# A change to a kernel

A Trainium2 kernel in raw Bass. Each change is traced through the code before it is run; then its result is given, and at the end why.

## The inputs

From the reference program:

~~~python
kernel_name = 'mk_conv_seq_d4_conv_nchw192_r4_7481a6'
~~~

The reference program's inputs, by name, type and shape:

~~~text
x: float32 [16, 48, 16, 16]
L0_conv_en_g: float32 [48]
L0_conv_en_b: float32 [48]
L0_conv_n1_g: float32 [6, 48]
L0_conv_n1_b: float32 [6, 48]
L0_conv_qkv_w: float32 [6, 144, 48]
L0_conv_qkv_b: float32 [6, 144]
L0_conv_proj_w: float32 [6, 48, 48]
L0_conv_proj_b: float32 [6, 48]
L0_conv_rpb: float32 [6, 225, 6]
L0_conv_n2_g: float32 [6, 48]
L0_conv_n2_b: float32 [6, 48]
L0_conv_fc1_w: float32 [6, 192, 48]
L0_conv_fc1_b: float32 [6, 192]
L0_conv_fc2_w: float32 [6, 48, 192]
L0_conv_fc2_b: float32 [6, 48]
L0_conv_fn_g: float32 [48]
L0_conv_fn_b: float32 [48]
L0_conv_conv_w: float32 [48, 48, 3, 3]
L1_conv_norm1_g: float32 [48]
L1_conv_norm1_b: float32 [48]
L1_conv_w_sed: float32 [16, 48, 48]
L1_conv_proj_w: float32 [48, 48]
L1_conv_proj_b: float32 [48]
L1_conv_norm2_g: float32 [48]
L1_conv_norm2_b: float32 [48]
L1_conv_fc1_w: float32 [48, 192]
L1_conv_fc1_b: float32 [192]
L1_conv_fc2_w: float32 [192, 48]
L1_conv_fc2_b: float32 [48]
L2_conv_w1: float32 [12, 48]
L2_conv_gamma: float32 [12]
L2_conv_beta: float32 [12]
L2_conv_running_mean: float32 [12]
L2_conv_running_var: float32 [12]
L2_conv_w2: float32 [432, 12]
L2_conv_b2: float32 [432]
L2_conv_bias: float32 [48]
L3_conv_W_in: float32 [96, 48]
L3_conv_W_dw: float32 [96, 1, 3, 3]
L3_conv_b_dw: float32 [96]
L3_conv_W_xd: float32 [16, 96]
L3_conv_W_w: float32 [1152, 16]
L3_conv_W_l: float32 [384, 16]
L3_conv_W_u: float32 [384, 16]
L3_conv_W_d: float32 [384, 16]
L3_conv_w_m: float32 [4]
L3_conv_grn_gamma: float32 [96]
L3_conv_grn_beta: float32 [96]
L3_conv_ln_w: float32 [96]
L3_conv_ln_b: float32 [96]
L3_conv_W_out: float32 [48, 96]
~~~

## The kernel

This version passes the check below. Parts that the changes do not touch are left out, as marked.

~~~python
import numpy as np
from contextlib import ExitStack
import concourse.bass as bass
from concourse import mybir
from concourse.alu_op_type import AluOpType as ALU
F32 = mybir.dt.float32
BF16 = mybir.dt.bfloat16
ACT = mybir.ActivationFunctionType
AX = mybir.AxisListType
B, C, IMG = 16, 48, 16
HEADS, HD, BLOCKS, MLP = 6, 8, 6, 192
N = 64
# ... lines 13 to 15 left out
FIN_BANK, CONV_BANK, BACK_BANK = (0, 1, 2, 3, 2, 3, 2, 3), (0, 1, 4, 5), (6, 2, 7, 3)
SLOTS = BLOCKS * CHUNKS
TILES = 4
SC = HEADS * N
HP = HEADS // 2
VW = 2 * HD
VO = SC // HD + HEADS
PADW = IMG + 2
# ... lines 24 to 27 left out
WIN = 113
KA = C + 1
# ... lines 30 to 33 left out
V_PROJ, V_PB, V_PCM, V_F1A, V_F1B, V_F2A, V_F2B, V_GA, V_GC, V_FB, V_YB = (int(n) for n in np.cumsum(
# ... lines 35 to 38 left out
Q_XD, Q_OUT, Q_ONE, Q_IND, Q_BDW, Q_LN, Q_GRN, Q_WM, Q_MASK = (int(n) for n in np.cumsum(
# ... lines 40 to 42 left out
U_W1, U_W2, U_BN, U_B2, U_BIAS = (int(n) for n in np.cumsum([0, 64, 4 * 112, 4, 4]))
L2_COLS = U_BIAS + 1
M_MEAN, M_VAR, M_GM, M_OUT, M_ALL = (int(n) for n in np.cumsum([0, 1, 1, 1, 2]))
A_YQ, A_LN, A_GUESS, A_SUM, A_OUT = 0, 3, 4, 5, 11
# ... lines 47 to 52 stand in the diff
    pass
def build(nc, x_tok, wpack, rpb_raw, mask_in, ident_in, ident2_in, en_in, fn_in,
          conv_in, sed_in, sign_in, l1_in, l2_in,
          front_in, taps_in, gates_in, l3_in, spread_in, out):
    with ExitStack() as ctx:
# ... lines 58 to 77 left out
        a2 = sb("a2", [64 + C, 8, PADW, PADW])
# ... lines 79 to 83 left out
        l2w = sb("l2w", [128, L2_COLS])
        neg_half8 = sb("neg_half8", [128, 16])
# ... lines 86 to 89 left out
        ypad = l01("ypad", [64 + C, B, PADW, PADW])
        conv_w = l01("conv_w", [64 + C, 6, 64])
        signs = l01("signs", [128, 288])
        l1w = l01("l1w", [128, L1_COLS])
# ... lines 94 to 107 left out
        for s in range(2):
# ... lines 109 to 122 left out
            t.g1, t.g2 = l0(f"ga{s}", [128, 2, 256]), l0(f"gb{s}", [128, 256])
# ... lines 124 to 130 left out
        g1 = l1("hid1", [128, 2, 3, 512])
        z2, xs2 = l1("z2", [128, 32, 64]), l1("xs2", [128, 4, 512])
# ... lines 133 to 135 left out
        st1 = l1("st1", [128, 4, 4, 8])
        pmean = l1("pmean", [128, 5])
        pooled = l1("pooled", [64 + C, 8])
        t2 = l1("t2", [64, 8])
        wt2 = l1("wt2", [64 + C, 4, 8])
        y2 = l1("y2", [128, 8, 256])
        x2 = l1("x2", [64 + C, 8, IMG, PADW])
        l1("above_sums", [128, 2560])
        a3 = [l1(f"a3{i}", [64 + C, 8, PADW, PADW]) for i in range(2)]
# ... lines 145 to 185 left out
        ld_sed, sed_ready, ld_late, conv_ready, late_set = (sem(n) for n in (
# ... lines 187 to 189 left out
        var_ready, rstd_ready, norm_ready, zT_done, xs_ready, bias_added = (sem(n) for n in (
            "var_ready", "rstd_ready", "norm_ready", "zT_done", "xs_ready", "bias_added"))
        dve_step, sed_done, h_ready, proj1_done, fc1_done, g1_ready, fc2_done, yb_ready, y2_ready = (sem(n) for n in (
            "dve_step", "sed_done", "h_ready", "proj1_done", "fc1_done", "g1_ready", "fc2_done", "yb_ready", "y2_ready"))
        pb_ready, pooled_ready, t_done, t_ready, wt_done, wt_ready, bn_ready, a_begun, a_ready = (sem(n) for n in (
            "pb_ready", "pooled_ready", "t_done", "t_ready", "wt_done", "wt_ready", "bn_ready", "a_begun", "a_ready"))
        ld_gates = sem("ld_gates")
        maps_copied = sems("maps_copied", 2)
# ... lines 198 to 224 left out
        B8 = [t[:, i, :] for t in (*sc_bank, hid_bank, y_bank, z_bank) for i in range(t.shape[1])]
# ... lines 226 to 232 left out
        def _(sp):
# ... lines 234 to 241 left out
            for dst, src in ((ident2[:], ident2_in), (fn_gb[:], fn_in), (perms[:], ident_in[:, 1:3])):
                sp.dma_start(dst, src).then_inc(ld_const, 16)
# ... lines 244 to 252 left out
            for dst, src in ((conv_w[:], conv_in), (l1w[:], l1_in), (l2w[:], l2_in), (front_w[:], front_in),
                             (taps_w[:], taps_in), (l3w[:], l3_in), (spread[:], spread_in)):
                sp.dma_start(dst, src).then_inc(ld_late, 16)
# ... lines 256 to 268 left out
        def _(pool):
# ... lines 270 to 277 left out
            def rstd_e(g):
                lo, hi = EMBED[g]
                pool.wait_ge(emb, 4 * g + 4)
                pool.tensor_tensor(ste[:, 2, TILES * lo:TILES * hi], ste[:, 1, TILES * lo:TILES * hi], neg_half[:, 0:TILES * (hi - lo)],
                                   ALU.pow).then_inc(emb_rstd, 1)
            def set_values():
# ... lines 284 to 286 left out
                for s, t in enumerate(st):
# ... lines 288 to 297 left out
            def rstd_a(n):
                if live(n):
                    pool.wait_ge(var1, n + 1)
                    pool.tensor_tensor(st[n % 2].sta[:, 1], st[n % 2].sta[:, 0], neg_half[:, 0:TILES], ALU.pow).then_inc(rstd1, 1)
            def rstd_b(n):
                if live(n):
                    pool.wait_ge(var2, n + 1)
                    pool.tensor_tensor(st[n % 2].stb[:, 1], st[n % 2].stb[:, 0], neg_half[:, 0:TILES], ALU.pow).then_inc(rstd2, 1)
            def add_b2(n):
                if live(n):
# ... lines 308 to 311 left out
                    b2 = weights(n)[:, W_B2:W_B2 + C].unsqueeze(1).to_broadcast([128, TILES, C])
                    pool.tensor_tensor(x, x, b2, ALU.add).then_inc(b2_added, 1)
            def rstd_f(c):
                pool.wait_ge(varf, c + 1)
                pool.tensor_tensor(stf[:, 1], stf[:, 0], neg_half[:, 0:TILES], ALU.pow).then_inc(rstdf, 1)
# ... lines 317 to 335 left out
            pool.wait_ge(y_dve, CHUNKS)
            pool.wait_ge(ld_late, 16 * 7)
            pool.memset(neg_half8[:], -0.5).then_inc(late_set, 1)
            pool.memset(half8[:], 0.5).then_inc(late_set, 1)
# ... lines 340 to 350 stand in the diff
                pool.wait_ge(norm_ready, e + 1)
                pool.tensor_tensor(chunk(xc1, e), chunk(xc1, e), l1w[:, V_PB:V_PB + C].unsqueeze(1).to_broadcast([128, 8, C]),
                                   ALU.add).then_inc(bias_added, 1)
            bn = [l2w[0:64, U_BN + k:U_BN + k + 1] for k in range(4)]
            for n, op in enumerate((
                    lambda: pool.tensor_scalar(bn[3], bn[3], EPS, None, ALU.add),
                    lambda: pool.tensor_tensor(bn[3], bn[3], neg_half8[0:64, 0:1], ALU.pow),
                    lambda: pool.tensor_tensor(bn[0], bn[0], bn[3], ALU.mult),
                    lambda: pool.tensor_tensor(bn[2], bn[2], bn[0], ALU.mult),
                    lambda: pool.tensor_tensor(bn[1], bn[1], bn[2], ALU.subtract),
                    lambda: pool.tensor_scalar(bn[0], bn[0], 1.0 / 256, None, ALU.mult))):
                if n:
                    pool.wait_ge(bn_ready, n)
# ... lines 364 to 381 stand in the diff
                pool.wait_ge(tail_act[hb], A_SUM + 6)
                pool.tensor_tensor(gxs[hb][:, 1, 0:6], gxs[hb][:, 0, 0:6], half8[:, 0:6], ALU.pow).then_inc(tail_pool[hb], 1)
            def accumulate(dst, src, done):
                pool.dma_start(dst, src, accum_op=ALU.add).then_inc(done, 16)
            def magnitudes(u):
                for k in range(2):
                    for h, (lo, hi) in enumerate(PIECES):
# ... lines 389 to 408 left out
        def _(dve):
# ... lines 410 to 412 left out
            def wide(ap, n):
                return ap.unsqueeze(2).to_broadcast([128, n, C])
# ... lines 415 to 427 left out
            def embed_finish(g):
# ... lines 429 to 434 left out
                dve.tensor_tensor(x, x, en_gb[:, 0].unsqueeze(1).to_broadcast([128, n, C]), ALU.mult).then_inc(emb_done, 1)
                dve.wait_ge(emb_done, 4 * g + 2)
                dve.tensor_tensor(x, x, en_gb[:, 1].unsqueeze(1).to_broadcast([128, n, C]), ALU.add).then_inc(emb_done, 1)
# ... lines 438 to 441 left out
            def centre(b):
# ... lines 443 to 446 left out
                dve.scalar_tensor_tensor(w, wmean[:].unsqueeze(2).to_broadcast([128, 6, C]), -1.0 / C, w,
# ... lines 448 to 462 left out
            def normal_a(n):
# ... lines 464 to 473 left out
                for half in range(2):
                    rows = slice(64 * half, 64 * half + 64)
# ... lines 476 to 481 left out
            def take_k(n):
                if live(n):
# ... lines 484 to 486 left out
                    dve.tensor_tensor(st[n % 2].k[:], hid_bank[0:120, 1, 0:256].unsqueeze(1).to_broadcast([120, 3, 256]),
                                      fn_gb[:, 2:5].unsqueeze(2).to_broadcast([120, 3, 256]), ALU.mult).then_inc(k_ready, 1)
            def take_v(n):
# ... lines 490 to 495 left out
                for b in range(2):
                    src = y_ps[64 * b:64 * b + 64, 0:4 * C].rearrange("p (q h c) -> p q h c", q=4, h=HP)
# ... lines 498 to 520 left out
            def divide(n):
# ... lines 522 to 528 left out
                dve.tensor_tensor(t.on[:, :, 0:C].rearrange("p q (h c) -> p q h c", c=HD),
                                  o[:, :, 0:C].rearrange("p q (h c) -> p q h c", c=HD),
                                  t.rd[:].unsqueeze(3).to_broadcast([128, 4, HEADS, HD]), ALU.mult).then_inc(on_ready, 1)
# ... lines 532 to 589 left out
            def fill(c):
                dve.wait_ge(pe_fin, c + 1)
                src = B8[FIN_BANK[c]][64:64 + C, 0:256].rearrange("p (b y x) -> p b y x", b=2, x=IMG)
                for s in range(2):
                    dst = ypad[64 * s:64 * s + C, 2 * c:2 * c + 2, 9 - s:17 - s, 1:1 + IMG]
# ... lines 595 to 614 left out
            for k in range(SLOTS + 6):
# ... lines 616 to 657 left out
                if 42 <= k < 50:
# ... lines 659 to 662 left out
                    dve.tensor_tensor(sw, sw, signs[:, ks].unsqueeze(2).to_broadcast([128, 36, 16]), ALU.mult).then_inc(sed_ready, 1)
# ... lines 664 to 689 left out
            def b8(ap):
                return ap.unsqueeze(2).to_broadcast([128, 8, C])
            def variance_1(e):
                step(dve.tensor_tensor(chunk(sq1, e), chunk(xc1, e), chunk(xc1, e), ALU.mult))
                step(dve.tensor_reduce(st1[:, e, 1], chunk(sq1, e), AX.X, ALU.add))
                dve.tensor_scalar(st1[:, e, 2], st1[:, e, 1], 1.0 / C, EPS, ALU.mult, ALU.add).then_inc(var_ready, 1)
            def first_norm(e):
                dve.wait_ge(back_done, e + 1)
                tokens = B8[BACK_BANK[e]][:].rearrange("p (t c) -> p t c", c=64)[:, :, 0:C]
                step(dve.tensor_reduce(st1[:, e, 0], tokens, AX.X, ALU.add))
                step(dve.scalar_tensor_tensor(chunk(xc1, e), b8(st1[:, e, 0]), -1.0 / C, tokens, ALU.mult, ALU.add))
                variance_1(e)
            def first_normal(e):
                dve.wait_ge(rstd_ready, e + 1)
                rstd = st1[:, e, 3].rearrange("p (i h) -> p i h", h=2).unsqueeze(3).to_broadcast([128, 4, 2, C])
                dve.tensor_tensor(z1[:, e].rearrange("p h (i c) -> p i h c", c=C), chunk(xc1, e).rearrange("p (i h) c -> p i h c", h=2),
                                  rstd, ALU.mult).then_inc(norm_ready, 1)
            def add_projected(e):
                dve.wait_ge(proj1_done, e + 1)
# ... lines 709 to 716 stand in the diff
                dve.tensor_copy(y2[:, 2 * e:2 * e + 2, :].rearrange("p b k -> p (b k)"), B8[CONV_BANK[e]][:]).then_inc(dve_maps, 1)
            take_map(1)
            for e in range(2):
                first_norm(e)
                first_normal(e)
            w = l1w[:, V_PROJ:V_PCM].rearrange("p (g c) -> p g c", c=C)
            step(dve.tensor_reduce(pmean[:], w, AX.X, ALU.add))
            dve.scalar_tensor_tensor(w, pmean[:].unsqueeze(2).to_broadcast([128, 5, C]), -1.0 / C, w, ALU.mult, ALU.add).then_inc(pb_ready, 1)
            dve.wait_ge(pb_ready, 1)
            step(dve.tensor_scalar(minus[:], ident[:], -1.0, None, ALU.mult))
            step(dve.tensor_tensor(taps_w[:], taps_w[:], front_w[:].unsqueeze(1).to_broadcast([64 + C, 6, DIN]), ALU.mult))
# ... lines 728 to 733 left out
            for g in (4, 5):
                cols = graw[:, g * 4 * DIN:(g + 1) * 4 * DIN].rearrange("p (d c) -> p d c", d=4)
                step(dve.tensor_tensor(cols, cols, l3w[:, Q_WM:Q_WM + 4].unsqueeze(2).to_broadcast([128, 4, DIN]), ALU.mult))
            step(dve.tensor_copy(gpart[0][:], graw[:]))
            step(dve.scalar_tensor_tensor(graw[:], gpart[0][:], l3w[:, Q_MASK:Q_MASK + 1], graw[:], ALU.mult, ALU.add))
            step(dve.tensor_copy(gpart[1][:], graw[:]))
# ... lines 740 to 773 stand in the diff
                dve.tensor_copy(xb[32:64, c, :], B8[PX_BANK[c]][32:64, :]).then_inc(xb_mid, 1)
            def first_magnitudes():
                for g in range(G):
                    cols = slice(512 * g, 512 * (g + 1))
# ... lines 778 to 796 left out
            def unit(u):
# ... lines 798 to 801 left out
                for i in range(6):
# ... lines 803 to 806 left out
                    dst = by_step((xd if d else ysum[hb])[:, 512 * g:512 * (g + 1)]) if i % 2 else states(g)
                    dve.tensor_tensor(dst, by_step(B8[3 + i % 3][:]), seen(hb, d, g), ALU.mult).then_inc(lud_taken, 1)
# ... lines 809 to 814 left out
                if u == 0:
                    dve.wait_ge(late_set, 10)
# ... lines 817 to 909 left out
        def _(act):
            def affine_a(n):
# ... lines 912 to 920 left out
                act.activation(t.xa[0:WIN], y_ps[0:WIN, 0:256], ACT.Identity, scale=w[0:WIN, W_GB:W_GB + 1],
                               bias=w[0:WIN, W_GB + 1:W_GB + 2]).then_inc(xa_ready, 1)
            def affine_b(n):
                if live(n):
# ... lines 925 to 929 left out
                    act.activation(t.xb[0:WIN], y_ps[0:WIN, 0:256], ACT.Identity, scale=w[0:WIN, W_GB + 2:W_GB + 3],
                                   bias=w[0:WIN, W_GB + 3:W_GB + 4]).then_inc(xb_in, 1)
            def take_q(n):
                if live(n):
# ... lines 934 to 936 left out
                    act.activation(st[n % 2].q[:], hid_bank[0:120, 0, 0:256], ACT.Copy, scale=HD ** -0.5).then_inc(q_ready, 1)
# ... lines 938 to 942 left out
            def take_PT(n, u):
                if live(n):
# ... lines 945 to 947 left out
                    act.activation(st[n % 2].pt[:, u::2].rearrange("p v h n -> p v (h n)"), sc_bank[u][:, :, 0:SC],
                                   ACT.Copy).then_inc(pt_ready[u], 1)
            def gelu_a(n):
                if live(n):
# ... lines 952 to 955 left out
                    act.activation(t.g1[:], hid_bank[:, :, 0:256], ACT.Gelu).then_inc(g1_made, 1)
            def gelu_b(n):
                if live(n):
# ... lines 959 to 962 left out
                    act.activation(t.g2[:], z_ps[:, 0:256], ACT.Gelu).then_inc(g2_made, 1)
            def fill(c):
                act.wait_ge(pe_fin, c + 1)
                src = B8[FIN_BANK[c]][0:C, 0:256].rearrange("p (b y x) -> p b y x", b=2, x=IMG)
                for s in range(2):
                    dst = ypad[64 * s:64 * s + C, 2 * c:2 * c + 2, 1 - s:9 - s, 1:1 + IMG]
                    op = act.activation(dst, src, ACT.Identity, scale=fn_gb[0:C, 0:1], bias=fn_gb[0:C, 1:2])
                op.then_inc(y_act, 1)
            def table_high(b):
                cols = slice(T_OFF[b], T_OFF[b] + SC * (1 + b % 2))
                act.wait_ge(ld_rpb[b], 16)
                act.activation(bias_hm[0:64, cols], rpb_sb[:, cols], ACT.Copy).then_inc(hi_done, 1)
            def table_middle(b):
# ... lines 976 to 978 left out
                act.activation(bias_hm[64:128, T_OFF[b]:T_OFF[b] + w], rest, ACT.Copy)
                for u in range(1 + b % 2):
                    op = act.activation(bias_lm[0:64, L_OFF[b] + w * u:L_OFF[b] + w * (u + 1)], rest, ACT.Copy)
# ... lines 982 to 1007 left out
            def take_map(e):
                act.wait_ge(conv_done, e + 1)
                act.activation(y2[:, 2 * e:2 * e + 2, :].rearrange("p b k -> p (b k)"), B8[CONV_BANK[e]][:], ACT.Copy).then_inc(act_maps, 1)
# ... lines 1011 to 1019 left out
            for e in range(4):
                act.wait_ge(zT_done, e + 1)
                for tiles, cols, col in ((slice(0, 4), slice(0, 256), V_GA), (slice(4, 6), slice(256, 384), V_GA + 2)):
                    act.activation(windows(tiles, e), B8[CONV_BANK[e]][:, cols].rearrange("p (y i x) -> p y i x", y=16, x=4), ACT.Identity,
                                   scale=l1w[:, col:col + 1], bias=l1w[:, col + 1:col + 2]).then_inc(xs_ready, 1)
# ... lines 1025 to 1027 left out
            for e in range(4):
                y = y2[0:64 + C, 2 * e:2 * e + 2, :].rearrange("p b k -> p (b k)")
                act.activation(y, y, ACT.Identity, bias=l1w[0:64 + C, V_YB:V_YB + 1]).then_inc(y2_ready, 1)
            by_row = hs[:].rearrange("p j (y i x) -> p j i y x", i=4, x=4)
            for b in range(3):
                act.wait_ge(sed_done, b + 1)
                for part in range(2):
                    if b < 2:
                        rows, dst = (slice(0, 96), by_row[0:96, 0, 2 * b:2 * b + 2]) if part == 0 else (slice(96, 128), by_row[64:96, 1, 2 * b:2 * b + 2])
# ... lines 1037 to 1060 stand in the diff
                    act.wait_ge(gate_done[k], 3 * u + g + 1)
                    if u == 1 and k and g == 0:
                        act.wait_ge(first_added, 6)
                    if u > 1 and k and g % 2 == 0:
                        act.wait_ge(sum_ready[g // 2], 32 * (u - 1))
# ... lines 1066 to 1068 left out
                    else:
                        act.activation(gate[u % 2][:, k, cols], B8[k][:], ACT.Copy).then_inc(gate_taken[k], 1)
            def first_guess(u):
                for h, (lo, hi) in enumerate(PIECES):
# ... lines 1073 to 1078 left out
                    act.activation(guess[:, lo:hi], gsum[u % 2][:, lo:hi], ACT.Ln, bias=gate_eps[:]).then_inc(guess_ready, 1)
                for h, (lo, hi) in enumerate(PIECES):
                    act.wait_ge(guess_ready, 4 * u + h + 1)
                    act.activation(guess[:, lo:hi], guess[:, lo:hi], ACT.Exp, scale=-1.0).then_inc(guess_ready, 1)
            def take_x3(m):
                hb, g = m // 3, m % 3
                act.wait_ge(x3_done, m + 1)
                cols = slice(512 * g, 512 * (g + 1))
                straight = x3[:, hb, cols].rearrange("p (x y b) -> p b y x", y=16, b=2)
                crossed = x3t[:, hb, cols].rearrange("p (y x b) -> p b y x", x=16, b=2)
                for dst in (straight, crossed):
                    act.activation(dst, B8[X3_BANK[m]][:].rearrange("p (b y x) -> p b y x", b=2, x=16), ACT.Identity,
                                   bias=l3w[:, Q_BDW + g:Q_BDW + g + 1]).then_inc(x3_ready, 1)
            def round_px(c):
                act.wait_ge(px_done, c + 1)
                act.activation(xb[:, c, :], B8[PX_BANK[c]][:], ACT.Copy).then_inc(px_hi, 1)
            def middle_px(c):
                act.wait_ge(px_rest, c + 1)
                act.activation(xb[32:64, c, :], B8[PX_BANK[c]][32:64, :], ACT.Copy).then_inc(xb_mid, 1)
            def low_px(c):
                act.wait_ge(px_last, c + 1)
                act.activation(xb[96:128, c, :], B8[PX_BANK[c]][96:128, :], ACT.Copy).then_inc(xb_low, 1)
            def split_px(cs):
                for take in (round_px, middle_px, low_px):
# ... lines 1103 to 1116 stand in the diff
            for g in range(G):
                take_gates(0, g)
            first_guess(0)
            def tail(hb, stages):
# ... lines 1121 to 1126 left out
                if 1 in stages:
                    r = mag[hb][:, 0:512]
                    act.wait_ge(tail_pe[hb], M_VAR + 1)
                    act.activation(r, B8[TAIL_BANK[hb] + 1][:], ACT.Ln, scale=1.0 / DIN, bias=fold[:, 9:10]).then_inc(tail_act[hb], 1)
                    act.wait_ge(tail_act[hb], A_LN + 1)
                    act.activation(r, r, ACT.Exp, scale=-0.5).then_inc(tail_act[hb], 1)
                if 2 in stages:
                    for g in range(G):
                        cols = slice(512 * g, 512 * (g + 1))
                        act.wait_ge(tail_dve[hb], D_YN + g + 1)
                        for b in range(2):
                            j = 2 * g + b
                            act.activation(yc[:, 512 * g + 256 * b:512 * g + 256 * b + 256], yqs[hb][:, cols].rearrange("p (q b) -> p b q", b=2)[:, b],
                                           ACT.Square, scale=l3w[:, Q_LN + g:Q_LN + g + 1], bias=l3w[:, Q_LN + G + g:Q_LN + G + g + 1],
                                           accum_out=gxs[hb][:, 0, j:j + 1]).then_inc(tail_act[hb], 1)
                if 3 in stages:
                    act.wait_ge(tail_dve[hb], D_V2 + 6)
                    for q in range(2):
                        act.wait_ge(tail_pe[hb], M_OUT + q + 1)
                        act.activation(ob[hb][:, q], B8[TAIL_BANK[hb] + q][0:64 + C, :], ACT.Copy).then_inc(tail_act[hb], 1)
            for u in range(1, 8):
# ... lines 1148 to 1153 left out
                if u == 1:
                    take_x3(3)
                    take_x3(4)
                if u == 2:
                    take_x3(5)
# ... lines 1159 to 1165 left out
        def _(pe):
# ... lines 1167 to 1183 left out
            def project_qk(n):
# ... lines 1185 to 1192 left out
                for part, col in enumerate((W_Q, W_K)):
                    op = pe.matmul(hid_bank[0:120, part, 0:256], w[0:WIN, col:col + 120], t.xa[0:WIN, :], start=True, stop=True)
# ... lines 1195 to 1207 left out
            def bias(n, u):
# ... lines 1209 to 1217 left out
                for r in range(2):
                    for part in range(2):
                        if shifted(n):
                            off = (T_OFF[b], L_OFF[b] + 768 * u)[part] + SC * r
                            rhs = (bias_hm, bias_lm)[part][:, off:off + SC]
                            dst = sc_bank[u][:, r, 0:SC]
                        else:
                            off = (T_OFF[b], L_OFF[b])[part] + 192 * r
                            rhs = (bias_hm, bias_lm)[part][:, off:off + 192].unsqueeze(1).to_broadcast([128, 2, 192])
                            dst = sc_bank[u][:, r, 0:SC].rearrange("p (v c) -> p v c", v=2)
                        pe.matmul(dst, ident2[:], rhs, start=(part == 0), stop=(part == 1))
            def scores(n):
# ... lines 1230 to 1234 left out
                for v in range(2):
                    for b in range(2):
                        for r in range(2):
                            for u in range(2):
                                rows, cols = slice(64 * r + 32 * u, 64 * r + 32 * u + 24), slice(128 * v + 64 * b, 128 * v + 64 * b + 64)
# ... lines 1240 to 1271 left out
            def values_T(n):
# ... lines 1273 to 1277 left out
                for v in range(2):
# ... lines 1279 to 1282 left out
                    else:
                        dst = cols[:, :, 0:4:3]
# ... lines 1285 to 1315 left out
            def fc1_a(n):
# ... lines 1317 to 1324 left out
                for u in range(2):
                    rows = slice(64 * u, 64 * u + KA)
                    op = pe.matmul(hid_bank[:, u, 0:256], weights(n)[rows, W_1A:W_1A + 128], st[n % 2].xb[rows, :], start=True, stop=True)
                op.then_inc(pe_f1a, 1)
            def fc2(n):
# ... lines 1330 to 1334 left out
                for b in range(2):
                    pe.matmul(z_ps[:, 96 * b:96 * b + 96], t.g2[:, 128 * b:128 * b + 128], w[:, W_2B:W_2B + 96], start=True, stop=True,
                              skip_group_check=True)
                    for u in range(2):
                        col = 96 * b + C * u
# ... lines 1340 to 1377 left out
            for k in range(SLOTS + 4):
# ... lines 1379 to 1385 left out
                bias(k - 1, 0)
                bias(k - 1, 1)
# ... lines 1388 to 1415 left out
            for e in range(4):
                bank = B8[CONV_BANK[e]]
                pe.wait_ge(norm_ready, e + 1)
# ... lines 1419 to 1423 left out
                op.then_inc(zT_done, 1)
            pe.wait_ge(xs_ready, 8)
# ... lines 1426 to 1434 left out
            for e in range(4):
                dst = B8[4 + e][:, 0:8 * C].rearrange("p (i h c) -> p i h c", h=2, c=C)
                for h in range(2):
                    for j in range(2):
                        op = pe.matmul(dst[:, 2 * j:2 * j + 2, h], hs[:, j, tokens_of(e, h)], l1w[0:96, V_PROJ + 96 * j:V_PROJ + 96 * j + 96],
                                       start=True, stop=True)
                op.then_inc(proj1_done, 1)
            for e in range(4):
                for i in range(4):
# ... lines 1444 to 1485 stand in the diff
                for i in range(4):
                    op = pe.matmul(B8[bk][32 * i:32 * i + 32, :], gw[:, q, u % 4, cols], xb[:, 4 * hb + i, :], start=True, stop=True)
                op.then_inc(done, 1)
            def gates(u, groups=range(G)):
# ... lines 1490 to 1503 left out
            def conv3(*ms):
                for m in ms:
                    hb = m // 3
                    for h in range(2):
                        pe.wait_ge(maps_copied[h], 4 * hb + 4)
# ... lines 1509 to 1512 left out
                for part in range(2):
                    for kx in range(3):
                        for order in (ms, ) if part else [(m,) for m in ms]:
                            for i in range(4):
                                for m in order:
                                    hb, g = m // 3, m % 3
                                    j = 4 * (i % 2) + 2 * hb
                                    if part == 0:
                                        rows, ky, tap = slice(0, 64 + C), 0, kx
                                    elif m == ms[0]:
                                        rows, ky, tap = slice(0, C), 2, 3 + kx
                                    else:
                                        rows, ky, tap = slice(64, 64 + C), 1, 3 + kx
                                    op = pe.matmul(B8[X3_BANK[m]][32 * i:32 * i + 32, :], taps_w[rows, tap, 32 * g:32 * g + 32],
                                                   a3[i // 2][rows, j:j + 2, ky:ky + 16, kx:kx + 16],
# ... lines 1528 to 1530 left out
            def project_px(cs):
# ... lines 1532 to 1538 left out
                for g in range(G):
                    for c in cs:
                        rows = slice(32 * (c % 4), 32 * (c % 4) + 32)
                        op = pe.matmul(B8[PX_BANK[c]][:], l3w[rows, Q_XD + 128 * g:Q_XD + 128 * (g + 1)],
                                       x3[rows, c // 4, 512 * g:512 * (g + 1)], start=(g == 0), stop=(g == G - 1))
# ... lines 1544 to 1563 left out
            def tail(hb, stages):
# ... lines 1565 to 1586 left out
                if 3 in stages:
                    for q in range(2):
                        for g in range(G):
                            pe.wait_ge(tail_dve[hb], D_V2 + 2 * g + 2)
                            col = Q_OUT + 112 * (2 * g + q)
                            op = pe.matmul(B8[TAIL_BANK[hb] + q][0:112, :], l3w[:, col:col + 112], ysum[hb][:, 512 * g:512 * (g + 1)],
# ... lines 1593 to 1598 stand in the diff
            for u in range(8):
                in_gates(u)
                if u == 0:
                    gates(1, (0,))
# ... lines 1603 to 1659 left out
def pack_l0(qkv_w, qkv_b, proj_w, proj_b, n1_g, n1_b, n2_g, n2_b, fc1_w, fc1_b, fc2_w, fc2_b):
    wp = np.zeros((BLOCKS, 128, W_COLS), np.float32)
    for l in range(BLOCKS):
        w = wp[l]
        for u in range(2):
            ch, one = slice(64 * u, 64 * u + C), 64 * u + C
            for h in range(HEADS):
                for part, col in enumerate((W_Q, W_K)):
                    src, dst = slice(C * part + HD * h, C * part + HD * h + HD), slice(col + 64 * (h // 3) + 32 * u + HD * (h % 3), col + 64 * (h // 3) + 32 * u + HD * (h % 3) + HD)
                    w[ch, dst], w[one, dst] = qkv_w[l][src].T, qkv_b[l][src]
            dst = slice(W_V + C * u, W_V + C * u + C)
            w[ch, dst], w[one, dst] = qkv_w[l][96:144].T, qkv_b[l][96:144]
            w[ch, W_1A:W_1A + 128], w[one, W_1A:W_1A + 128] = fc1_w[l][0:128].T, fc1_b[l][0:128]
            dst = slice(W_1B + 64 * u, W_1B + 64 * u + 64)
            w[ch, dst], w[one, dst] = fc1_w[l][128:192].T, fc1_b[l][128:192]
            dst = slice(W_PROJ + C * u, W_PROJ + C * u + C)
            w[ch, dst], w[one, dst] = proj_w[l].T, proj_b[l]
            w[64 * u:64 * u + 64, W_2B + C * u:W_2B + C * u + C] = fc2_w[l][:, 128:192].T
            for j, a in enumerate((n1_g, n1_b, n2_g, n2_b)):
# ... lines 1679 to 1683 left out
def sedenion_signs():
    def conj(x):
        return x if len(x) == 1 else np.concatenate([conj(x[:len(x) // 2]), -x[len(x) // 2:]])
    def mult(a, b):
# ... lines 1688 to 1690 left out
        a1, a2, b1, b2 = a[:h], a[h:], b[:h], b[h:]
# ... lines 1692 to 1694 left out
def late_arrays(inp):
# ... lines 1696 to 1702 left out
    rows = np.arange(128)
# ... lines 1704 to 1758 left out
        rows = slice(32 * i, 32 * i + 32)
# ... lines 1760 to 1781 left out
    bias, mask = bias_layout(l0["rpb"])
# ... lines 1783 to 1820 left out
~~~

## The check

Each version is built for the chip and then run in the instruction-level simulator with its race detector on. The run must end, and the outputs must be finite and agree with the reference within bounds. A version can fail by a data race, a semaphore race, a deadlock, NaN or inf, wrong values, a read of memory that it has not written, or a refusal by the build. The simulator fills memory that was never written with NaN and refuses most reads of bytes that still belong to an earlier tile.

## Change 1, to the kernel above

~~~diff
--- before.py
+++ after.py
@@ -47,6 +47,8 @@
 D_YC, D_YN, D_V2, D_ALL = (int(n) for n in np.cumsum([0, 3, 3, 6]))
 X3_BANK = (3, 6, 7, 6, 7, 6)
 TAIL_BANK = (6, 0)
+PAIR_ORDER = (0, 2, 1, 3)
+POOL_BANK = (0, 2, 1, 0)
 PX_BANK = (4, 5, 6, 7, 6, 7, 6, 7)
 Y_ADDED = [16 * (2 * u + 1 - u // 4) for u in range(7)]
 class Step:
@@ -340,11 +342,11 @@
             pool.memset(gate_eps[:], GATE_EPS).then_inc(late_set, 1)
             pool.memset(z2[:, :, C:64], 0.0).then_inc(late_set, 1)
             pool.wait_ge(late_set, 4)
-            def rstd_1(k, e):
-                pool.wait_ge(var_ready, 4 * k + e + 1)
+            def rstd_1(e):
+                pool.wait_ge(var_ready, e + 1)
                 pool.tensor_tensor(st1[:, e, 3], st1[:, e, 2], neg_half8[:, 0:8], ALU.pow).then_inc(rstd_ready, 1)
             for e in range(4):
-                rstd_1(0, e)
+                rstd_1(e)
             pool.tensor_tensor(l1w[:, V_YB:V_YB + 1], l1w[:, V_YB:V_YB + 1], l1w[:, V_YB + 1:V_YB + 2], ALU.add).then_inc(yb_ready, 1)
             pool.wait_ge(pb_ready, 1)
             for e in range(4):
@@ -364,18 +366,26 @@
                 op().then_inc(bn_ready, 1)
             for t in (x2, a2, *a3):
                 pool.memset(t[:], 0.0).then_inc(late_set, 1)
-            for e in range(4):
-                rstd_1(1, e)
+            for k in range(4):
+                pool.wait_ge(var_ready, 4 + k + 1)
+                pool.tensor_tensor(st1[:, PAIR_ORDER[k], 3], st1[:, PAIR_ORDER[k], 2], neg_half8[:, 0:8], ALU.pow).then_inc(rstd_ready, 1)
             pool.wait_ge(late_set, 8)
-            for p, e in enumerate((0, 2, 1, 3)):
-                pool.wait_ge(a_ready, 6 * p + 6)
-                for shift in range(2):
-                    src = a2[64:64 + C, 2 * e:2 * e + 2, shift:PADW, :]
-                    dst = a3[1][64 * shift:64 * shift + C, 2 * e:2 * e + 2, 0:PADW - shift, :]
-                    if p or shift:
-                        pool.wait_ge(maps_copied[1], 2 * p + shift)
-                    pool.tensor_copy(dst, src).then_inc(maps_copied[1], 1)
-            pool.wait_ge(maps_copied[1], 8)
+            copied = [0, 0]
+            for k, e in enumerate(PAIR_ORDER):
+                pool.wait_ge(a_ready, 6 * k + 6)
+                for half in range(2):
+                    if k == 1 and half == 0:
+                        copied[0] += 2
+                        continue
+                    for shift in range(2):
+                        src = a2[64 * half:64 * half + C, 2 * e:2 * e + 2, shift:PADW, :]
+                        dst = a3[half][64 * shift:64 * shift + C, 2 * e:2 * e + 2, 0:PADW - shift, :]
+                        if copied[half]:
+                            pool.wait_ge(maps_copied[half], copied[half])
+                        pool.tensor_copy(dst, src).then_inc(maps_copied[half], 1)
+                        copied[half] += 1
+            for half in range(2):
+                pool.wait_ge(maps_copied[half], 8)
             for row in (0, LINE - 2):
                 pool.memset(hst[:, :, :, row:row + 2], 0.0).then_inc(late_set, 1)
             def tail_norms(hb):
@@ -709,8 +719,9 @@
                 dve.wait_ge(bias_added, e + 1)
                 xc = chunk(xc1, e).rearrange("p t c -> p (t c)")
                 step(dve.tensor_tensor(xc, B8[4 + e][:, 0:8 * C], xc, ALU.add))
-            def second_normal(e):
-                dve.wait_ge(rstd_ready, 4 + e + 1)
+            def second_normal(k):
+                e = PAIR_ORDER[k]
+                dve.wait_ge(rstd_ready, 4 + k + 1)
                 dve.tensor_tensor(chunk(z2, e)[:, :, 0:C], chunk(xc1, e), b8(st1[:, e, 3]), ALU.mult).then_inc(norm_ready, 1)
             def take_map(e):
                 dve.wait_ge(conv_done, e + 1)
@@ -740,34 +751,50 @@
             step(dve.scalar_tensor_tensor(gates_w[:], gpart[1][:], l3w[:, Q_MASK + 1:Q_MASK + 2], graw[:], ALU.mult, ALU.add))
             add_projected(0)
             variance_1(0)
-            for e in (1, 2, 3):
+            for e in PAIR_ORDER[1:]:
                 add_projected(e)
             second_normal(0)
-            for e in (1, 2, 3):
-                variance_1(e)
-                if e > 1:
-                    second_normal(e - 1)
+            for k in (1, 2, 3):
+                variance_1(PAIR_ORDER[k])
+                if k > 1:
+                    second_normal(k - 1)
             second_normal(3)
-            dve.wait_ge(late_set, 5)
-            for e in range(4):
+            def second_maps(k):
+                e = PAIR_ORDER[k]
                 dve.wait_ge(y2_ready, e + 1)
-                dve.wait_ge(fc2_done, e + 1)
+                dve.wait_ge(fc2_done, k + 1)
                 step(dve.tensor_tensor(x2_pair(e), B8[e][0:64 + C, :].rearrange("p (i y x) -> p i y x", i=4, x=4),
                                        y2[0:64 + C, 2 * e:2 * e + 2, :].rearrange("p b (y x i) -> p i (b y) x", x=4, i=4), ALU.add))
                 dve.tensor_reduce(pooled[:, 2 * e:2 * e + 2], x2[:, 2 * e:2 * e + 2, :, 1:1 + IMG], AX.XY, ALU.add).then_inc(pooled_ready, 1)
-            dve.wait_ge(wt_done, 1)
-            dve.tensor_tensor(wt2[:], B8[5][0:112, 0:32].rearrange("p (t b) -> p t b", t=4),
-                              l2w[0:112, U_B2:U_B2 + 4].unsqueeze(2).to_broadcast([112, 4, 8]), ALU.add).then_inc(wt_ready, 1)
-            dve.wait_ge(wt_ready, 1)
-            for p, j0 in enumerate((0, 4, 2, 6)):
+            def tap_weights(k):
+                e = PAIR_ORDER[k]
+                dve.wait_ge(wt_done, k + 1)
+                dve.tensor_tensor(wt2[:, :, 2 * e:2 * e + 2], B8[POOL_BANK[k]][0:112, 8:16].rearrange("p (t b) -> p t b", t=4),
+                                  l2w[0:112, U_B2:U_B2 + 4].unsqueeze(2).to_broadcast([112, 4, 2]), ALU.add).then_inc(wt_ready, 1)
+            def row_taps(k):
+                j0 = 2 * PAIR_ORDER[k]
+                dve.wait_ge(wt_ready, k + 1)
                 for tap in range(3):
                     for j in (j0, j0 + 1):
                         if tap:
-                            dve.wait_ge(a_ready, 6 * p + 2 * tap - 1 + j - j0)
+                            dve.wait_ge(a_ready, 6 * k + 2 * tap - 1 + j - j0)
                         else:
-                            dve.wait_ge(a_begun, 2 * p + j - j0 + 1)
+                            dve.wait_ge(a_begun, 2 * k + j - j0 + 1)
                         dve.scalar_tensor_tensor(a2[:, j, 2:17, 1:17], x2[:, j, 0:15, tap:tap + 16], wt2[:, tap, j:j + 1],
                                                  a2[:, j, 2:17, 1:17], ALU.mult, ALU.add).then_inc(a_ready, 1)
+            dve.wait_ge(late_set, 5)
+            second_maps(0)
+            second_maps(1)
+            tap_weights(0)
+            row_taps(0)
+            second_maps(2)
+            tap_weights(1)
+            row_taps(1)
+            second_maps(3)
+            tap_weights(2)
+            tap_weights(3)
+            row_taps(2)
+            row_taps(3)
             dve.wait_ge(a_ready, 24)
             def middle_px(c):
                 dve.wait_ge(px_rest, c + 1)
@@ -1037,24 +1064,44 @@
                     else:
                         rows, dst = slice(64 * part, 64 * part + 64), by_row[0:64, 1, part::2]
                     act.activation(dst, B8[b][rows, :].rearrange("p (m y x) -> p m y x", m=2, x=4), ACT.Gelu).then_inc(h_ready, 1)
-            for e in range(4):
-                act.wait_ge(zT_done, 4 + e + 1)
+            def second_affine(k):
+                e = PAIR_ORDER[k]
+                act.wait_ge(zT_done, 4 + k + 1)
                 act.activation(xs2[0:64 + C, e, :], B8[4][0:64 + C, :], ACT.Identity, scale=l1w[0:64 + C, V_GC:V_GC + 1],
                                bias=l1w[0:64 + C, V_GC + 1:V_GC + 2]).then_inc(xs_ready, 1)
-                if e > 1:
-                    act.wait_ge(fc2_done, e - 1)
-                for u in range(3):
-                    act.wait_ge(fc1_done, 3 * e + u + 1)
-                    act.activation(g1[:, e % 2, u, :], B8[5 + u][:], ACT.Gelu,
+            def gelu_late(k, us):
+                if k > 1:
+                    act.wait_ge(fc2_done, k - 1)
+                for u in us:
+                    act.wait_ge(fc1_done, 3 * k + u + 1)
+                    act.activation(g1[:, k % 2, u, :], B8[5 + u][:], ACT.Gelu,
                                    bias=l1w[:, V_FB + u // 2:V_FB + u // 2 + 1]).then_inc(g1_ready, 1)
+            def squeeze_act(k):
+                e = PAIR_ORDER[k]
+                act.wait_ge(t_done, k + 1)
+                act.activation(t2[:, 2 * e:2 * e + 2], B8[POOL_BANK[k]][0:64, 0:2], ACT.Relu, scale=l2w[0:64, U_BN:U_BN + 1],
+                               bias=l2w[0:64, U_BN + 1:U_BN + 2]).then_inc(t_ready, 1)
+            def first_tap(k):
+                act.wait_ge(wt_ready, k + 1)
+                for j in (2 * PAIR_ORDER[k], 2 * PAIR_ORDER[k] + 1):
+                    act.activation(a2[:, j, 1:17, 1:17], x2[:, j, :, 0:16], ACT.Identity, scale=wt2[:, 3, j:j + 1],
+                                   bias=l2w[0:112, U_BIAS:U_BIAS + 1]).then_inc(a_begun, 1)
+            second_affine(0)
+            gelu_late(0, (0, 1))
+            second_affine(1)
+            gelu_late(0, (2,))
             act.wait_ge(bn_ready, 6)
-            act.wait_ge(t_done, 1)
-            act.activation(t2[:], B8[4][0:64, 0:8], ACT.Relu, scale=l2w[0:64, U_BN:U_BN + 1], bias=l2w[0:64, U_BN + 1:U_BN + 2]).then_inc(t_ready, 1)
-            act.wait_ge(late_set, 8)
-            act.wait_ge(wt_ready, 1)
-            for j in (0, 1, 4, 5, 2, 3, 6, 7):
-                act.activation(a2[:, j, 1:17, 1:17], x2[:, j, :, 0:16], ACT.Identity, scale=wt2[:, 3, j:j + 1],
-                               bias=l2w[0:112, U_BIAS:U_BIAS + 1]).then_inc(a_begun, 1)
+            for k in range(1, 4):
+                if k > 1:
+                    squeeze_act(k - 2)
+                gelu_late(k, (0, 1))
+                if k < 3:
+                    second_affine(k + 1)
+                gelu_late(k, (2,))
+                if k == 2:
+                    act.wait_ge(late_set, 8)
+                if k > 1:
+                    first_tap(k - 2)
             def take_gates(u, g):
                 cols = slice(512 * g, 512 * (g + 1))
                 for k in range(3):
@@ -1103,14 +1150,18 @@
                     for c in cs:
                         take(c)
             act.preload_act_table_set("natural_log_exp_and_others")
-            for p, e in enumerate((0, 2, 1, 3)):
-                act.wait_ge(a_ready, 6 * p + 6)
-                for shift in range(2):
-                    src = a2[0:C, 2 * e:2 * e + 2, shift:PADW, :]
-                    dst = a3[0][64 * shift:64 * shift + C, 2 * e:2 * e + 2, 0:PADW - shift, :]
-                    act.activation(dst.rearrange("p b y x -> p b (y x)"), src.rearrange("p b y x -> p b (y x)"), ACT.Copy).then_inc(maps_copied[0], 1)
-            for m in range(3):
-                take_x3(m)
+            act.wait_ge(a_ready, 12)
+            for shift in range(2):
+                src = a2[0:C, 2 * PAIR_ORDER[1]:2 * PAIR_ORDER[1] + 2, shift:PADW, :]
+                dst = a3[0][64 * shift:64 * shift + C, 2 * PAIR_ORDER[1]:2 * PAIR_ORDER[1] + 2, 0:PADW - shift, :]
+                act.activation(dst.rearrange("p b y x -> p b (y x)"), src.rearrange("p b y x -> p b (y x)"), ACT.Copy).then_inc(maps_copied[0], 1)
+            squeeze_act(2)
+            squeeze_act(3)
+            take_x3(0)
+            take_x3(1)
+            first_tap(2)
+            first_tap(3)
+            take_x3(2)
             for take in (round_px, low_px):
                 for c in range(4):
                     take(c)
@@ -1444,42 +1495,60 @@
                     for h in range(2):
                         pe.matmul(B8[e][64 * h:64 * h + 64, 128 * i:128 * i + 128], l1w[0:96, V_PCM + 64 * i:V_PCM + 64 * i + 64],
                                   hs[:, i // 2, tokens_of(e, h)], start=(i == 0), stop=False, skip_group_check=True)
-            def second_T(e):
-                pe.wait_ge(norm_ready, 4 + e + 1)
-                if e:
-                    pe.wait_ge(xs_ready, 8 + e)
+            def second_T(k):
+                e = PAIR_ORDER[k]
+                pe.wait_ge(norm_ready, 4 + k + 1)
+                if k:
+                    pe.wait_ge(xs_ready, 8 + k)
                 for i in range(4):
                     pair = z2[:, 8 * e + 2 * i:8 * e + 2 * i + 2, :].rearrange("p h k -> p (h k)")
                     op = pe.transpose(B8[4][0:112, 128 * i:128 * i + 128], pair[:, 0:112], ident[:])
                 op.then_inc(zT_done, 1)
-            def fc1_late(e):
-                pe.wait_ge(xs_ready, 8 + e + 1)
-                for u in range(3):
-                    if e:
-                        pe.wait_ge(g1_ready, 3 * (e - 1) + u + 1)
+            def fc1_late(k, us):
+                pe.wait_ge(xs_ready, 8 + k + 1)
+                for u in us:
+                    if k:
+                        pe.wait_ge(g1_ready, 3 * (k - 1) + u + 1)
                     rows, col = ((slice(0, C), V_F1A), (slice(64, 64 + C), V_F1A), (slice(0, 64 + C), V_F1B))[u]
-                    pe.matmul(B8[5 + u][:], l1w[rows, col:col + 128], xs2[rows, e, :], start=True, stop=True).then_inc(fc1_done, 1)
-            def fc2_late(e):
+                    pe.matmul(B8[5 + u][:], l1w[rows, col:col + 128], xs2[rows, PAIR_ORDER[k], :], start=True, stop=True).then_inc(fc1_done, 1)
+            def fc2_images(k):
                 for h in range(2):
-                    pe.wait_ge(g1_ready, 3 * e + h + 1)
-                    pe.matmul(B8[e][64 * h:64 * h + C, :], l1w[:, V_F2A:V_F2A + C], g1[:, e % 2, h, :], start=False, stop=False,
+                    pe.wait_ge(g1_ready, 3 * k + h + 1)
+                    pe.matmul(B8[PAIR_ORDER[k]][64 * h:64 * h + C, :], l1w[:, V_F2A:V_F2A + C], g1[:, k % 2, h, :], start=False, stop=False,
                               skip_group_check=True)
-                pe.wait_ge(g1_ready, 3 * e + 3)
-                pe.matmul(B8[e][0:64 + C, :], l1w[:, V_F2B:V_F2B + 64 + C], g1[:, e % 2, 2, :], start=False, stop=True,
+            def fc2_rest(k):
+                pe.wait_ge(g1_ready, 3 * k + 3)
+                pe.matmul(B8[PAIR_ORDER[k]][0:64 + C, :], l1w[:, V_F2B:V_F2B + 64 + C], g1[:, k % 2, 2, :], start=False, stop=True,
                           skip_group_check=True).then_inc(fc2_done, 1)
+            def squeeze(k):
+                e = PAIR_ORDER[k]
+                pe.wait_ge(pooled_ready, k + 1)
+                pe.matmul(B8[POOL_BANK[k]][0:64, 0:2], l2w[0:112, U_W1:U_W1 + 64], pooled[:, 2 * e:2 * e + 2], start=True, stop=True).then_inc(t_done, 1)
+            def excite(k):
+                e = PAIR_ORDER[k]
+                pe.wait_ge(t_ready, k + 1)
+                for tap in range(4):
+                    op = pe.matmul(B8[POOL_BANK[k]][0:112, 8 + 2 * tap:10 + 2 * tap], l2w[0:64, U_W2 + 112 * tap:U_W2 + 112 * (tap + 1)],
+                                   t2[:, 2 * e:2 * e + 2], start=True, stop=True)
+                op.then_inc(wt_done, 1)
             second_T(0)
-            for e in range(4):
-                fc1_late(e)
-                if e < 3:
-                    second_T(e + 1)
-                fc2_late(e)
-            pe.wait_ge(pooled_ready, 4)
-            pe.matmul(B8[4][0:64, 0:8], l2w[0:112, U_W1:U_W1 + 64], pooled[:], start=True, stop=True).then_inc(t_done, 1)
-            pe.wait_ge(t_ready, 1)
-            for tap in range(4):
-                op = pe.matmul(B8[5][0:112, 8 * tap:8 * tap + 8], l2w[0:64, U_W2 + 112 * tap:U_W2 + 112 * (tap + 1)], t2[:],
-                               start=True, stop=True)
-            op.then_inc(wt_done, 1)
+            fc1_late(0, (0, 1, 2))
+            second_T(1)
+            for k in range(4):
+                fc2_images(k)
+                if 0 < k < 3:
+                    squeeze(k - 1)
+                if k < 3:
+                    fc1_late(k + 1, (0, 1))
+                fc2_rest(k)
+                if k < 3:
+                    fc1_late(k + 1, (2,))
+                if 0 < k < 3:
+                    excite(k - 1)
+                if k < 2:
+                    second_T(k + 2)
+            squeeze(2)
+            squeeze(3)
             gw = gates_w[:].rearrange("p (g d c) -> p g d c", g=6, d=4)
             def gate_mm(u, g, q, bk, done):
                 hb, cols = u // 4, slice(32 * g, 32 * g + 32)
@@ -1593,6 +1662,8 @@
                                            start=(g == 0), stop=(g == G - 1))
                         op.then_inc(tail_pe[hb], 1)
             conv3(0, 1)
+            excite(2)
+            excite(3)
             conv3(2)
             project_px(range(4))
             gates(0)
~~~

### Trace

1. The diff, hunk by hunk.
- Constants: `PAIR_ORDER = (0, 2, 1, 3)`, `POOL_BANK = (0, 2, 1, 0)`.
- Pool: `rstd_1` loses its k and the second rstd pass runs in pair order. The a2→a3 copies now cover both halves, except k=1 half 0. They increment `maps_copied[0]` and `maps_copied[1]`.
- DVE: `second_normal(k)`, `add_projected` and `variance_1` go in pair order. `second_maps`, `tap_weights` and `row_taps` are per pair, over x2, pooled, wt2 and a2.
- ACT: `second_affine`, `gelu_late`, `squeeze_act` and `first_tap` are interleaved. Only pair 2's half 0 is still copied here, also incrementing `maps_copied[0]`. `take_x3(0)` and `take_x3(1)` move before `first_tap(2)`.
- PE: pair-ordered transposes and fc1/fc2, per-pair `squeeze`/`excite` in banks 0, 2, 1, 0, and `excite(2)`, `excite(3)` after `conv3(0, 1)`.

2. Second normalisation. DVE runs `variance_1` for e = 0, 2, 1, 3, giving `var_ready` 5, 6, 7, 8. Pool waits `4 + k + 1` and handles `PAIR_ORDER[k]`. `second_normal(k)` waits `rstd_ready` 4+k+1 and uses the same e. `add_projected(2)` waits for `bias_added` 3, which Pool posts before this pass. All indices agree.

3. Can PE and ACT block each other? First trip: `second_T(0)`, `fc1_late(0)`, and `second_T(1)` waits `xs_ready` 9, which `second_affine(0)` posts. ACT posts g1_ready 1, 2, then affine 1 (`zT_done` 6), then g1_ready 3. PE at k=0 needs g1 1, 2, then fc1(1) needs `xs_ready` 10, then g1 3, then `second_T(2)` needs 10. ACT's affine 2 waits `zT_done` 7, which does not need g1_ready 6. It closes.

4. Middle trip. PE k=1: `fc2_images(1)` needs g1_ready 5, and `squeeze(0)` needs pooled_ready 1, which follows fc2_done 1. ACT k=2 waits `t_done` 1, then fc1_done 7, 8. PE provides these with `xs_ready` 11, then `fc2_rest(1)`, `excite(0)` (t_ready 1) and `second_T(3)`. ACT's affine 3 gets `zT_done` 8. `first_tap(0)` waits wt_ready 1. DVE needs fc2_done 2 and wt_done 1, both already issued by PE, so it proceeds.

5. Last trip. ACT k=3 waits t_done 2, and `squeeze(1)` follows g1_ready 8. `first_tap(1)` waits wt_ready 2. DVE reaches `tap_weights(1)` after `second_maps(2)` (fc2_done 3) and row_taps(0) (a_begun 1, 2). PE's `excite(1)` needs t_ready 2, already posted. `fc2_rest(3)` gives fc2_done 4, so pooled_ready 4 releases `squeeze(3)`. There is no cycle.

6. Does conv3 wait on something behind it? `conv3(0, 1)` has hb=0, waits both `maps_copied` at 4, and reads j = 0, 4 onward, meaning pairs 0 and 2. These need only a_ready 12. `excite(2)` then needs t_ready 3, which ACT posts before `take_x3(0)`. `first_tap(2)` waits wt_ready 3, after `excite(2)`. This makes progress.

7. Pool banks. `squeeze(0)` overwrites bank 0 after pooled_ready 1, so DVE has read it. `squeeze(1)` uses bank 2 after 2, and `squeeze(2)` uses bank 1 after 3. `squeeze(3)` reuses bank 0: DVE's read in `tap_weights(0)` precedes `second_maps(3)`, with row_taps(0) waiting `wt_ready` 1, and ACT's read is covered by t_ready 1. `excite` writes columns 8:16 on rows 0:112, exactly what `tap_weights` reads. Each `start=True` clears only bits, per the Trainium skill's page on PSUM, and nothing accumulates there later. Bank 3 for conv3 is free after pooled_ready 4.

8. Does `gates(0)` hit banks 0 or 1 while DVE reads them? `take_x3(2)` follows `first_tap(3)`, which waits wt_ready 4, and `project_px` reads the x3 that it makes. The wait of `project_px` is in left-out lines, but an x3_ready wait there would order the gates.

9. g1, taps and a_ready. gelu(k) waits fc2_done k-1 before reusing `g1[:, k % 2]`. row_taps counts 6k+1 to 6k+6, which matches. ACT waits late_set 8 before the first a2 write. wt2, t2 and pooled columns of different pairs are disjoint. Whether x3 or x3t share bytes with x2 or wt2, still live at the earlier `take_x3(0)`, depends on left-out allocations.

10. `maps_copied[0]`, now incremented by two engines. Pool k=0, half 0: shift 0 copies with no wait and increments, and shift 1 first does `pool.wait_ge(maps_copied[half], copied[half])` with value 1. ACT does `act.wait_ge(a_ready, 12)` and two copies, each incrementing the same semaphore. Is ACT held behind Pool's first copies? Its a_ready 12 comes from DVE's `row_taps(1)`. That waits on wt_ready 2, a_begun 3 and 4 and earlier a_ready values, none of which depends on a Pool copy. ACT's other waits (t_done, fc1_done, late_set 8) do not either. So nothing orders ACT's increments after Pool's first one.

11. Consequence: the wait for 1 can be met by Pool's shift 0 copy or by ACT's first copy. If Pool's copy is slow, ACT can take the value to 1 or 2 first. The Trainium skill's architecture overview says that engines run in parallel and synchronise only through semaphores, so likely timing is no order. The wait would protect no shared bytes, since the two copies write different partitions of a3[0], so values would stay right, but the semaphore use is ambiguous.

12. Later waits on it. Pool k=2 waits for 4 = 2 Pool + 2 ACT, and Pool cannot add a fifth before that. So conv3's 4 and the later 8 are sound. For `maps_copied[1]` only Pool increments, 0 to 8. The fault is confined to the wait at 1.

13. Operand check. Pool copies a2 partitions 0:48 to a3[0] at 0 and 64, all in SBUF. The mirrored move from 64 to 0 existed before. It is legal.

14. Weighing. Dependencies, banks and pair indices hold in the printed lines. What stands is Pool's wait for `maps_copied[0]` at 1 with unordered ACT increments, present on every schedule as a missing order. A hidden alias under the early `take_x3` is a lesser possibility. The forecast is a semaphore race report, with the remaining chance that the detector accepts the increment order that actually occurs.

Verdict before the run: it fails with a semaphore race (chance of passing: 30 in 100).

### Result

The version failed with a semaphore race.

~~~text
SemaphoreRace: Activation (I-6463) increments semaphore 221:maps_copied0 from 2 to 3 and is not ordered after Pool (I-520)'s wait for it >= 1, which can be met by Pool (I-518) (incremented it to 1) and also by this update: on hardware the wait may pass after either.
~~~

## Trying a fix

Step 10 of the trace found it: `maps_copied0` is `maps_copied[0]`, Pool's I-518 is its shift 0 copy, I-520 carries the wait for 1, and I-6463 is Activation's first copy. Activation must start after Pool's second increment, which follows that wait.

~~~diff
--- before.py
+++ after.py
@@ -1152,4 +1152,5 @@
             act.preload_act_table_set("natural_log_exp_and_others")
             act.wait_ge(a_ready, 12)
+            act.wait_ge(maps_copied[0], 2)
             for shift in range(2):
                 src = a2[0:C, 2 * PAIR_ORDER[1]:2 * PAIR_ORDER[1] + 2, shift:PADW, :]
~~~

Only Pool's two copies of pair 0 can bring the count to 2, and the second follows the wait for 1, so Activation's increments now follow that wait. Pool's next increment waits for 4, so the new wait is unambiguous. Those Pool copies need only `a_ready` 6, so no cycle arises. The main remaining risk is an overlap of bytes under the early `take_x3(0)`, which rests on left-out allocations. Chance of passing: 83 in 100.

The patched version passed the check.

The run confirms that the patched version passes, though it was not run on a chip. The fault is cured with more order than needed: Activation's copies of pair 2 now give up any overlap with Pool's half-0 copies of pair 0, whose bytes differ. "Must" is too strong: by the printed code, dropping Pool's wait for 1, or letting Activation wait for 1 in place of 2, would also do. Waits for `var_ready` 8 and `late_set` 8 also stand earlier on Pool, but `a_ready` 6 is posted only after both counts, so they add no cycle.

## Why change 1 failed

The message reports a breach of this rule: a wait for at least a count must not be open to an increment ordered neither after the wait nor after the increments that the wait counted.

In the earlier kernel ACT alone raised `maps_copied[0]` and Pool alone `maps_copied[1]`, so no wait of this kind had two possible sources. On a chip an early pass of this wait would change no data by the printed code (not run), so only the checker objects.

The trace in hindsight. The forecast was right, and by the right cause. Steps 10 and 11 decided it, and step 12 also holds. Step 8 rested on left-out waits of `project_px` and the gates, and step 9 left the overlap of x3 with x2 or wt2 open. The patched version leaves both places as they were and passes, so the simulator raised nothing there. No second fault was asserted. Step 7 is too broad in "nothing accumulates there later": stage 3 of `tail` sums over `g` in `B8[TAIL_BANK[hb] + q]`, which is banks 0 and 1 for `hb` = 1. That does no harm, since each sum begins with `start=(g == 0)`.

To carry over. When work that raises a semaphore is split between two engines, list every increment of it and check for each wait that every increment it does not count is ordered after the wait or after the increments it counts. Ask also whether that wait protects any bytes at all.
